# A change to a kernel

A Trainium2 kernel in raw Bass. Each change is traced through the code before it is run; then its result is given, and at the end why.

## The inputs

From the reference program:

~~~python
kernel_name = 'mk_metaformer_d2_conv_nchw128_r4_d44d09'
~~~

The reference program's inputs, by name, type and shape:

~~~text
x: float32 [8, 32, 24, 24]
L0_conv_W_trans: float32 [96, 32]
L0_ffn_gate_w: float32 [16, 32]
L0_ffn_gate_b: float32 [16]
L0_ffn_weight1: float32 [16, 33, 128]
L0_ffn_weight2: float32 [16, 129, 32]
L1_conv_Wconv: float32 [32, 32]
L1_conv_bconv: float32 [32]
L1_conv_Wa: float32 [81, 81]
L1_conv_ba: float32 [81]
L1_conv_Wb: float32 [81, 81]
L1_conv_bb: float32 [81]
L1_conv_Wc: float32 [81, 81]
L1_conv_bc: float32 [81]
L1_ffn_ffn_w1: float32 [33, 19, 32, 128]
L1_ffn_ffn_b1: float32 [33, 19, 128]
L1_ffn_ffn_w2: float32 [33, 19, 128, 32]
L1_ffn_ffn_b2: float32 [33, 19, 32]
L1_ffn_wq: float32 [33, 19, 32, 32]
L1_ffn_wk: float32 [33, 19, 32, 32]
L1_ffn_wv: float32 [33, 19, 32, 32]
L1_ffn_wo: float32 [33, 19, 32, 32]
L1_ffn_attn_mask: bool [33, 19]
L1_ffn_ffn_mask: bool [33, 19]
~~~

## The kernel

This version passes the check below. Parts that the changes do not touch are left out, as marked.

~~~python
from contextlib import ExitStack
import concourse.bass as bass
import numpy as np
from concourse import mybir
B, C, HH, WW = 8, 32, 24, 24
S = HH * WW
P = 128
TB = P // C
T = B // TB
HS = S // 2
HEADS, HD, NBR = 4, C // 4, 9
PW = WW + 2
QS = S // 4
TRI = 3
E_, H1, K_ = 16, 128, 8
SC_, NCH = 96, S // 96
FULL, TAIL = S // P, S % P
R, NP = 9, 3
R2, NPT = R * R, NP * NP
RV = HH // NP
V2 = RV * RV
BAND = NP * V2
GRP = P // NPT
NGRP = -(-B * C // GRP)
GW = GRP * NPT
ALL = NGRP - 1
END = B * C - ALL * GRP
GW_END = END * NPT
GV, GV_END = GW + V2, GW_END + V2
NB_, NOPS = 33, 19
MWORDS = -(-NB_ * NOPS // 4)
NONE = 4 * 1000
INV = 1.0 / R
_COLS = [("idn", P), ("cen", P), ("mean", T * 32), ("heads", T * P), ("hsum", T * 32), ("own", B), ("blk", GV), ("blk_end", GV_END),
         ("ebias", P), ("istep", NB_)]
OFF, _o = {}, 0
for _n, _w in _COLS:
    OFF[_n] = (_o, _o + _w)
    _o += _w
NCST = _o
def constant_table():
    t = np.zeros((P, NCST), np.float32)
    p = np.arange(P)
    def put(name, a):
        t[:a.shape[0], OFF[name][0]:OFF[name][0] + a.shape[1]] = a
    same = (p[:, None] // C == p[None, :] // C).astype(np.float32)
# ... lines 47 to 63 left out
    put("blk", np.concatenate([(g[:, None] % GRP == g[None, :] % GRP).astype(np.float32) * np.float32(INV),
                               np.ones((GW, V2), np.float32)], 1))
    put("blk_end", np.concatenate([(g[:GW_END, None] % END == g[None, :GW_END] % END).astype(np.float32) * np.float32(INV),
                                   np.ones((GW_END, V2), np.float32)], 1))
    e = np.arange(E_)
    put("ebias", (e[:, None] == p[None, :] // B).astype(np.float32))
    put("istep", 4 * NOPS * np.arange(NB_, dtype=np.float32)[None, :])
    return t
def row_table():
    return 4 * np.arange(NB_ * NOPS, dtype=np.float32)[None, :]
def metaformer(nc, x, L0_conv_W_trans, L0_ffn_gate_w, L0_ffn_gate_b, L0_ffn_weight1, L0_ffn_weight2,
               L1_conv_Wconv, L1_conv_bconv, L1_conv_Wa, L1_conv_ba, L1_conv_Wb, L1_conv_bb, L1_conv_Wc,
               L1_conv_bc, L1_ffn_ffn_w1, L1_ffn_ffn_b1, L1_ffn_ffn_w2, L1_ffn_ffn_b2, L1_ffn_wq, L1_ffn_wk,
               L1_ffn_wv, L1_ffn_wo, L1_ffn_attn_mask, L1_ffn_ffn_mask, consts, row_codes, out):
    f32, i32, u32, u8 = mybir.dt.float32, mybir.dt.int32, mybir.dt.uint32, mybir.dt.uint8
    ALU, ACT, AX = mybir.AluOpType, mybir.ActivationFunctionType, mybir.AxisListType
    ctx = ExitStack()
    with ctx:
        def sb(name, shape, dt=f32):
            return ctx.enter_context(nc.sbuf_tensor(name, shape, dt))
        def sem(name):
            return ctx.enter_context(nc.semaphore(name))
        cst = sb("cst", [P, NCST])
        def con(name, rows=P, first=0):
            return cst[first:first + rows, OFF[name][0]:OFF[name][1]]
        idn = con("idn")
# ... lines 90 to 93 left out
        xc = sb("xc", [P, T, S])
        std = sb("std", [P, QS])
        rstd = sb("rstd", [P, QS])
# ... lines 97 to 104 left out
        gate_bd = sb("gate_bd", [P, T, P])
# ... lines 106 to 109 left out
        smax = sb("smax", [P, QS])
        srec = sb("srec", [P, QS])
        gb = sb("gb", [P, 1])
        logit = sb("logit", [P, S])
        rest = sb("rest", [P, S])
        share = sb("share", [P, P])
        prob = sb("prob", [P, S])
        pick = sb("pick", [P, S])
        top8 = sb("top8", [P, K_])
        ntop = sb("ntop", [P, 1])
        psum_ = sb("psum_", [P, 1])
        prec = sb("prec", [P, 1])
        yT = sb("yT", [P, FULL + 1, T, P])
# ... lines 123 to 150 left out
        one = sb("one", [1, 1])
# ... lines 152 to 160 left out
        both = sb("both", [1, NB_ * NOPS])
# ... lines 162 to 185 left out
        PS = ctx.enter_context(nc.psum_tensor("PS", [P, 8, 512], f32))
        x_ld = [sem(f"x_ld{i}") for i in range(3)]
        c0_in, c1_in, c2_in, gb_ld, w_ld, wconv_ld, ew_ld, mask_ld, out_st = (
            sem(n) for n in ("c0_in", "c1_in", "c2_in", "gb_ld", "w_ld", "wconv_ld", "ew_ld", "mask_ld", "out_st"))
# ... lines 190 to 193 left out
        xc_rdy, xc_copied, sq_rdy, var_rdy, std_rdy, rstd_rdy, rwide_rdy, y_rdy = (
            sem(n) for n in ("xc_rdy", "xc_copied", "sq_rdy", "var_rdy", "std_rdy", "rstd_rdy", "rwide_rdy", "y_rdy"))
# ... lines 196 to 202 left out
        logit_done, logit_rdy, yT_done, yT_rdy, top_rdy, ntop_rdy, rest_rdy, share_rdy, prob_rdy, prec_rdy = (
            sem(n) for n in ("logit_done", "logit_rdy", "yT_done", "yT_rdy", "top_rdy", "ntop_rdy", "rest_rdy",
                             "share_rdy", "prob_rdy", "prec_rdy"))
        pick_rdy, pickT_done, pickT_rdy, pool_done, pool_dve, pool_act, hid_done, hid_rdy = (
            sem(n) for n in ("pick_rdy", "pickT_done", "pickT_rdy", "pool_done", "pool_dve", "pool_act", "hid_done",
                             "hid_rdy"))
# ... lines 209 to 216 left out
            sem(n) for n in ("fw1_ld", "fb1_ld", "fb2_ld", "x3b_rdy", "fw_free", "z_done", "fin_rdy"))
        f1_done, relu_act, relu_dve, tok1_done, tok_relu, tok_done, tok_rdy, pool_steps = (
            sem(n) for n in ("f1_done", "relu_act", "relu_dve", "tok1_done", "tok_relu", "tok_done", "tok_rdy",
                             "pool_steps"))
        wc_rep = sem("wc_rep")
        tail_rdy, bc_ld, bc_set = (sem(n) for n in ("tail_rdy", "bc_ld", "bc_set"))
        row2_done, row2_rdy, row3_rdy = (sem(n) for n in ("row2_done", "row2_rdy", "row3_rdy"))
        waited, wide_first = sem("waited"), sem("wide_first")
        at_pe, at_dve, at_act = (sem(n) for n in ("at_pe", "at_dve", "at_act"))
        def half(t, first=0, step=2):
            return PS[:, first + step * t:first + step * t + 2, 0:HS]
        def quarters(a, t):
            return a[:, t, 0:S].rearrange("p (q s) -> p q s", q=4)
        def wide(i, t):
            if i == 3:
                return PS[:, VB[i] + 2 * t:VB[i] + 2 * t + 2, 0:HS].rearrange("p b (q s) -> p b q s", q=2)
            return PS[:, VB[i]:VB[i] + 4, t * QS:(t + 1) * QS]
        def wide_out(i, t, q):
            if i == 3:
                return PS[:, VB[i] + 2 * t + q // 2, (q % 2) * QS:(q % 2 + 1) * QS]
            return PS[:, VB[i] + q, t * QS:(t + 1) * QS]
        def wide_of(i, a, t):
            if i == 3:
                return a[:, t, 0:S].rearrange("p (b q s) -> p b q s", b=2, q=2)
            return quarters(a, t)
        def band_of(t, q):
            return cst[32 * q:32 * q + 32, OFF["heads"][0] + P * t:OFF["heads"][0] + P * (t + 1)]
        XB, VB = ((0, 2), (2, 0), (0, 6), (0, 2)), (4, 4, 2, 4)
        def cut(a, t):
            return a[:, t, 0:S].rearrange("p (g s) -> p g s", g=2)
        def patches(a, i):
            return a.rearrange("p (r i c j) -> p i j r c", r=RV, i=NP, c=RV)[:, i, :, :, :]
        def band(first, i):
            return PS[:, first + i // 2, (i % 2) * BAND:(i % 2 + 1) * BAND].rearrange("p (j r c) -> p j r c", j=NP, r=RV)
        def piece(i, t, g):
            return PS[:, XB[i][t] + g, 0:HS], slice(g * HS, (g + 1) * HS)
        def rows_of(a, i):
            return a.rearrange("p q (r i c j) -> p i q r c j", r=2, i=NP, c=RV)[:, i, :, :, :, :]
        def rows24(a):
            return a.rearrange("p g (r c) -> p g r c", c=WW)
        def inner(a, t):
            return a[:, t, 1:1 + HH, 1:1 + WW].rearrange("p (g r) c -> p g r c", g=2)
        QKV = [(0, 0, 0), (1, 0, 2), (0, 1, 4), (1, 1, 6), (2, 0, 0), (2, 1, 4)]
        Q_BANK = 0
        SCORE = (2, 3, 6)
        WT, WG = HS, HS + 96
        RING = ((0, 1), (4, 5), (6, 7))
        SUM_BANK = 7
        NDVE = 6
        GROUPS = T * NBR // TRI
        def ring(p):
            return RING[p % len(RING)]
        def taps(a, t, q, dy):
            v = a[:, t, 6 * q + dy:6 * q + dy + 6, 0:WW]
            return bass.AP(v.tensor, v.offset, [v.ap[0], [1, TRI], [PW, 6], [1, WW]])
        QUADS = [(g, min(4, NGRP - g)) for g in range(0, NGRP, 4)]
        GRAM_BANK = [2, 4, 6, 2, 4]
        YV_BANK = [0, 1, 6, 7, 2]
        BACK_BANK = [0, 4]
        MAB_BANK = [6, 7, 5, 0, 1]
        PICK_BANK = (7, 2)
        PROB_BANK = 2
        HID_BANK, EOUT_BANK = 4, 5
        SLOT = (0, 4)
        Z_BANK = (0, 6)
        WIDE_ORDER = ([(t, q) for t in range(T) for q in range(4)],
                      [(0, 0), (0, 2), (1, 1), (1, 3), (0, 1), (0, 3), (1, 0), (1, 2)])
        TOK = (4, 0)
        NHALF = 2 * T
        PAIRS = -(-NPT // 2)
        APE_I, ADVE_I, AACT_I = 3, 7, 1
        APE_B, ADVE_B, AACT_B = 2 + NCH * APE_I, 3 + NCH * ADVE_I, NCH * AACT_I
        FW_DMAS = 16 * 2
        ADVE_R = 1 + B * ADVE_B
        def pool_src(j, e):
            a = PS[j * C:(j + 1) * C, 3, e * B + j:e * B + j + 1]
            return bass.AP(a.tensor, a.offset, [a.ap[0], [TB * B, TB], [P + TB, T]])
        def pool_dst(j, e):
            a = pool_bd[e * C:(e + 1) * C, :, :].rearrange("c g (e t b) -> c e b g t", e=TB, t=T)
            return a[:, e, j, :, :]
        def gate_cols(j):
            a = gate_bd[j * C:(j + 1) * C, 0, j:j + 1]
            return bass.AP(a.tensor, a.offset, [a.ap[0], [P + TB, T], [B, E_]])
        def hid_cells():
            a = hid_x[:, 0, 0:B]
            return bass.AP(a.tensor, a.offset, [a.ap[0], [TB * 32, TB], [32 + B, TB], [1, B]])
        def flat2(a):
            return a.rearrange("p (g s) -> p g s", g=2)
        x_sem = (None, x1_rdy, x2_rdy, x3_rdy)
        y_sem = (y_rdy, y_rdy, y_rdy, h_upd)
        def pair(i):
            return min(2, NPT - 2 * i)
        def runs(a, i):
            return a[:, 0:ALL * GW].rearrange("k (g q) -> k g q", q=GW)[:, :, 2 * i * GRP:(2 * i + pair(i)) * GRP]
        def u_runs(i):
            return uT[:, 0:ALL * GV].rearrange("k (g q) -> k g q", q=GV)[:, :, 2 * i * GRP:(2 * i + pair(i)) * GRP]
        def gram_cells(k, n):
            return PS[0:GW, GRAM_BANK[k]:GRAM_BANK[k] + n // 2, 0:2 * GV].rearrange("p b (g c) -> p b g c", g=2)
        def by_patch(a, i):
            return a[:, 0:ALL * GW].rearrange("k (g p j) -> k p g j", g=ALL, p=NPT)[:, 2 * i:2 * i + pair(i), :, :]
        def gw_of(g):
            return GW if g < NGRP - 1 else GW_END
        def wait_for(eng, signal, value):
            eng.wait_ge(signal, value)
            if not isinstance(value, int):
                eng.sem_inc(waited, 1)
        def band_add(vec, t, i):
            px = slice(i * BAND, (i + 1) * BAND)
            return vec.tensor_tensor(patches(y[:, t, :], i), xs[3][:, t, px].rearrange("p (j r c) -> p j r c", j=NP, r=RV),
                                     h[:, t, px].rearrange("p (j r c) -> p j r c", j=NP, r=RV), ALU.add)
        def final_add(vec, t):
            for i in range(NP):
                last = band_add(vec, t, i)
            last.then_inc(fin_rdy, 1)
# ... lines 331 to 365 left out
                def of_step(w):
                    if len(w.shape) == 4:
                        return w.rearrange("b o c d -> (b o) c d")[bass.ds(rw, 1), :, :].rearrange("o c d -> (o c) d")
                    return w.rearrange("b o c -> (b o) c")[bass.ds(rw, 1), :].rearrange("o c -> c o")
# ... lines 370 to 389 left out
        def _(pool):
# ... lines 391 to 423 left out
            def tap(n):
                return prods[:, n // NBR, n % NBR, :]
            def into(a, b):
                return nc.gpsimd.tensor_tensor(tap(a), tap(a), tap(b), ALU.add).then_inc(padd_rdy, 1)
# ... lines 428 to 454 left out
            def x2_sum():
                pool.wait_ge(x1_half, 1)
                pool.wait_ge(x1_rdy, 1)
                for t in range(T):
                    pool.wait_ge(scat_copied, t + 1)
                    for i in range(NP):
                        px = xs[2][:, t, i * BAND:(i + 1) * BAND].rearrange("p (j r c) -> p j r c", j=NP, r=RV)
                        last = nc.gpsimd.tensor_tensor(px, patches(h[:, t, :], i), patches(xs[1][:, t, :], i), ALU.add)
                    last.then_inc(x2_rdy, 1)
# ... lines 464 to 477 left out
            nc.gpsimd.tensor_tensor(anyf[:, :], anyf[:, :], both[:, :], ALU.subtract).then_inc(code_st, 1)
            nc.gpsimd.tensor_tensor(bits, bits, rowc[:, :], ALU.add).then_inc(code_st, 1)
            pool.wait_ge(code_st, 5)
            nc.gpsimd.tensor_scalar(bits, bits, -float(NONE), None, ALU.add).then_inc(code_st, 1)
            pool.wait_ge(code_st, 6)
            nc.gpsimd.tensor_tensor(bits, bits, anyf[:, :], ALU.mult).then_inc(code_st, 1)
            pool.wait_ge(code_st, 7)
            nc.gpsimd.tensor_scalar(bits, bits, float(NONE), None, ALU.add).then_inc(code_st, 1)
            for t in range(T):
                pool.wait_ge(h_upd, t + 1)
# ... lines 488 to 490 left out
        def _(pe):
            def keep_clock(n, bank, width=HS):
                for i in range(n):
                    nc.tensor.matmul(PS[:, bank, 0:width], sq[:, 0, 0:P], sq[:, 0, 0:width], start=True, stop=True)
            def centre(i, src, t):
                for g in range(2):
                    pe.wait_ge(*((x_ld[(g, 2)[t]], 16) if i == 0 else (x_sem[i], t + 1)))
                    nc.tensor.matmul(PS[:, XB[i][t] + g, 0:HS], con("cen"), cut(src, t)[:, g, :],
                                     start=True, stop=True).then_inc(xc_rdy, 1)
            def variances(i):
                mean = con("mean").rearrange("p (t m) -> p t m", t=T)
                for t in range(T):
                    for q in range(4):
                        if q % 2 == 0:
                            pe.wait_ge(sq_rdy, 2 * (T * i + t) + q // 2 + 1)
                        last = nc.tensor.matmul(PS[32 * q:32 * q + 32, VB[i], 0:QS], mean[:, t, :], sq[:, t, q * QS:(q + 1) * QS],
                                                start=(t == 0), stop=(t == T - 1), skip_group_check=True)
                last.then_inc(var_rdy, 1)
                if i != 2:
                    keep_clock(2, VB[i] + 1)
                    keep_clock(1, VB[i] + 1, 96)
            def widen(i):
                pe.wait_ge(rstd_rdy, i + 1)
                for k, (t, q) in enumerate(WIDE_ORDER[i == 3]):
                    if i == 3 and k == 2 * T:
                        pe.wait_ge(wide_first, 1)
                    last = nc.tensor.matmul(wide_out(i, t, q), band_of(t, q), rstd[32 * q:32 * q + 32, :],
                                                start=True, stop=True, skip_group_check=True)
                    if i == 3 and k == 2 * T - 1:
                        last.then_inc(wide_first, 1)
                last.then_inc(rwide_rdy, 1)
                if i < 2:
                    pe.wait_ge(xc_copied, T * i + 1)
                    keep_clock(1, XB[i][0] + 1)
            def layernorm(i, src):
                for t in range(T):
                    centre(i, src, t)
                variances(i)
                widen(i)
# ... lines 530 to 534 left out
            pe.wait_ge(w_ld, 16 * 3)
            pe.wait_ge(xc_copied, 1)
            nc.tensor.transpose(PS[0:C, 0, WT:WT + 96], w_nat[:, :], idn[0:96, 0:96])
            nc.tensor.transpose(PS[0:C, 0, WG:WG + E_], gw_nat[:, :], idn[0:E_, 0:E_])
            nc.tensor.transpose(PS[0:C, 0, WG + E_:WG + E_ + C], wc_nat[:, :], idn[0:C, 0:C]).then_inc(wT_done, 1)
            pe.wait_ge(c1_in, 16)
            variances(0)
            widen(0)
            def qkv_product(i):
                w, t, bank = QKV[i]
                pe.wait_ge(y_rdy, t + 1)
                if i == 0:
                    pe.wait_ge(wT_copied, 2)
                if i == 1:
                    pe.wait_ge(xc_copied, T)
                if i >= 4:
                    pe.wait_ge(prod_rdy, NDVE * (i - 3))
                for g in range(2):
                    last = nc.tensor.matmul(PS[:, bank + g, 0:HS], qkv_bd[:, w, :], cut(y, t)[:, g, :], start=True, stop=True)
                last.then_inc(qkv_done, 1)
# ... lines 555 to 580 left out
            def sums(m):
                pe.wait_ge(sexp_rdy, m + 1)
                for n in range(m * TRI, (m + 1) * TRI):
                    last = nc.tensor.matmul(PS[:, SUM_BANK, 0:QS], idn, att[:, n, :], start=(n == 0), stop=(n == NBR - 1),
                                            skip_group_check=True)
                if m == NBR // TRI - 1:
                    last.then_inc(ssum_rdy, 1)
            def add_in(t, src, first=False, last=False):
                for g in range(2):
                    done = nc.tensor.matmul(PS[:, XB[1][t] + g, 0:HS], con("cen"), src[:, g * HS:(g + 1) * HS],
                                            start=first, stop=last, skip_group_check=True)
                    if last:
                        done.then_inc(xc_rdy, 1)
            def add_tap(n, last=False):
                add_in(n // NBR, prods[:, n // NBR, n % NBR, :], last=last)
            def spreads(g):
                t, m = divmod(g, NBR // TRI)
                pe.wait_ge(*((norm_dve, 1) if m == 0 else (norm_pool, m)))
                for h in range(2):
                    if g >= 2 or g + h == 2:
                        pe.wait_ge(tap_rdy, 4 * g - 2)
                    for q in (2 * h, 2 * h + 1):
                        last = nc.tensor.matmul(PS[:, ring(2 * g + h)[q % 2], 0:TRI * QS], band_of(t, q),
                                                attn[32 * q:32 * q + 32, m * TRI:(m + 1) * TRI, :], start=True, stop=True)
                    last.then_inc(spread_rdy, 1)
# ... lines 606 to 631 left out
            pe.wait_ge(padd_rdy, 7)
            add_tap(12)
            pe.wait_ge(padd_rdy, 8)
            add_tap(15)
            pe.wait_ge(vadd_rdy, 1)
            add_tap(14, last=True)
            variances(1)
            widen(1)
            def preload(t):
                for g in range(2):
                    nc.tensor.matmul(PS[:, XB[2][t] + g, 0:HS], idn, cut(xc, t)[:, g, :], start=True, stop=False,
                                     skip_group_check=True)
            for t in range(T):
                pe.wait_ge(xc_copied, 2 * T)
                pe.wait_ge(y_rdy, T + t + 1)
                for g in range(2):
                    last = nc.tensor.matmul(PS[:, g, 0:HS], gate_bd[:, t, :], cut(y, t)[:, g, :],
                                            start=(t == 0), stop=(t == T - 1), skip_group_check=True)
                    if t == T - 1:
                        last.then_inc(logit_done, 1)
            for c in range(FULL + 1):
                w = P if c < FULL else TAIL
                for t in range(T):
                    last = nc.tensor.transpose(PS[0:w, 4 + c // 2, ((c % 2) * T + t) * P:((c % 2) * T + t + 1) * P],
                                               y[:, t, c * P:c * P + w], idn)
                if c % 2 or c == FULL:
                    last.then_inc(yT_done, 1)
            pe.wait_ge(logit_rdy, 2)
            preload(0)
            keep_clock(2, 7)
            pe.wait_ge(share_rdy, 1)
            for c in range(FULL + 1):
                w = P if c < FULL else TAIL
                pe.wait_ge(pick_rdy, 1 if c * P + w <= HS else 2)
                last = nc.tensor.matmul(PS[0:w, PICK_BANK[c // FULL], (c % FULL) * P:(c % FULL + 1) * P], pick[:, c * P:c * P + w],
                                        share[:, :], start=True, stop=True, skip_group_check=True)
                if c >= FULL - 1:
                    last.then_inc(pickT_done, 1)
            keep_clock(1, 3)
            pe.wait_ge(yT_rdy, 3)
            for t in range(T):
                for c in range(FULL + 1):
                    w = P if c < FULL else TAIL
                    pe.wait_ge(pickT_rdy, 1 + c // FULL)
                    last = nc.tensor.matmul(PS[:, 3, P * t:P * (t + 1)], yT[0:w, c, t, :], pickT[0:w, c, :],
                                            start=(c == 0), stop=(c == FULL))
            last.then_inc(pool_done, 1)
            def scatter(t, kind):
                for g in range(2):
                    last = nc.tensor.matmul(PS[:, XB[2][t] + g, 0:HS], eout_bd[:, kind, TB * t:TB * (t + 1), :].rearrange("p b c -> p (b c)"),
                                            pick[:, g * HS:(g + 1) * HS], start=(kind == 0), stop=True, skip_group_check=True)
                    if kind == 1:
                        last.then_inc(xc_rdy, 1)
                if kind == 0:
                    last.then_inc(scat_done, 1)
            pe.wait_ge(ew_ld, 16 * 7)
            nc.tensor.matmul(PS[:, HID_BANK, 0:P], eb1[:, :], con("ebias", E_), start=True, stop=False, skip_group_check=True)
# ... lines 689 to 696 left out
            nc.tensor.matmul(PS[:, EOUT_BANK, 0:2 * C], con("ebias", E_), eb2[:, :, :].rearrange("e k c -> e (k c)"), start=True, stop=False,
                             skip_group_check=True)
# ... lines 699 to 711 left out
            pe.wait_ge(eobd_rdy, 2)
            pe.wait_ge(xc_copied, 2 * T + 1)
            scatter(0, 0)
            widen(2)
            pe.wait_ge(xc_copied, 2 * T + 2)
            scatter(1, 0)
            def pixels_out(i):
                if i < T:
                    pe.wait_ge(scat_copied, i + 1)
                pe.wait_ge(y_rdy, 2 * T + T * (i + 1 if i < 2 else NP))
                for t in range(T):
                    for k in range(pair(i)):
                        p = 2 * i + k
                        last = nc.tensor.matmul(PS[V2 * k:V2 * (k + 1), i, t * P:(t + 1) * P], y[:, t, p * V2:(p + 1) * V2], conv_bd[:, :],
                                                start=True, stop=True, skip_group_check=True)
                last.then_inc(pT_done, 1)
            def mab_product(i):
                pe.wait_ge(xT_rdy, i + 1)
                n, bank = pair(i) * GRP * ALL, MAB_BANK[i]
                last = nc.tensor.matmul(PS[:, bank, 0:n], mab[:, :], runs(xT, i), start=True, stop=True)
                if i == PAIRS - 1:
                    pe.wait_ge(tail_rdy, PAIRS)
                    last = nc.tensor.matmul(PS[:, bank, n:n + GW_END], mab[:, :], xT[:, ALL * GW:], start=True, stop=True)
                last.then_inc(u_done, 1)
# ... lines 736 to 740 left out
            def gram_products(k, part=slice(0, GV)):
                g0, n = QUADS[k]
                for i in range(n):
                    w = gw_of(g0 + i)
                    cols = slice((g0 + i) * GW, (g0 + i) * GW + w)
                    lo, hi = part.start, min(part.stop, w + V2)
                    last = nc.tensor.matmul(PS[0:w, GRAM_BANK[k] + i // 2, (i % 2) * GV + lo:(i % 2) * GV + hi], xT[:, cols],
                                            uT[:, (g0 + i) * GV + lo:(g0 + i) * GV + hi], start=True, stop=True,
                                            skip_group_check=True)
                if lo == 0:
                    last.then_inc(gram_done, 1)
            def yv_quad(k):
                g0, n = QUADS[k]
                pe.wait_ge(gram_rdy, k + 1)
                for i in range(n):
                    w = gw_of(g0 + i)
                    last = nc.tensor.matmul(PS[V2 * (i % 2):V2 * (i % 2 + 1), YV_BANK[k], i // 2 * GW:i // 2 * GW + w], gram[0:w, g0 + i, w:w + V2],
                                            gram[0:w, g0 + i, 0:w], start=True, stop=True, skip_group_check=True)
                last.then_inc(yv_done, 1)
# ... lines 760 to 773 left out
            def turn_back(t):
                for p in range(NPT):
                    last = nc.tensor.transpose(PS[:, BACK_BANK[t] + p // 6, (p % 6) * V2:(p % 6 + 1) * V2],
                                               yv3[:, p, t * P:(t + 1) * P], idn[0:V2, 0:V2])
                last.then_inc(back_done, 1)
# ... lines 779 to 786 left out
            def first_token(h_, bank):
                nc.tensor.transpose(PS[0:1, bank, 0:C], h_[0:C, 0, 0:1], idn[0:C, 0:C]).then_inc(row_done, 1)
# ... lines 789 to 811 left out
            def second(t, nf):
                wait_for(pe, relu_act, nf * NHALF + 3 + t)
                wait_for(pe, relu_dve, nf * NHALF + 2 + 2 * t)
                for i in range(NP):
                    for j in range(TB):
                        last = nc.tensor.matmul(PS[j * C:(j + 1) * C, Z_BANK[t] + i // 2, (i % 2) * BAND:(i % 2 + 1) * BAND], fw2[:, :],
                                                relu_h[:, t * TB + j, i * BAND:(i + 1) * BAND], start=True, stop=True,
                                                skip_group_check=True)
                    if i > 0:
                        last.then_inc(z_done, 1)
# ... lines 822 to 888 left out
        def _(act):
            act.dma_start(cst[:, 0:OFF["mean"][0]], consts[:, 0:OFF["mean"][0]]).then_inc(c0_in, 16)
            act.dma_start(x_in[:, 1, :], x[TB:B].rearrange("b c h w -> (b c) (h w)")).then_inc(x_ld[2], 16)
            def layernorm(i, eps):
                def squares(t):
                    for g in range(2):
                        act.wait_ge(xc_rdy, 2 * (T * i + t) + g + 1)
                        src, px = piece(i, t, g)
                        nc.scalar.activation(sq[:, t, px], src, ACT.Square).then_inc(sq_rdy, 1)
                def keep(t):
                    nc.scalar.copy(cut(xc, t), half(0, XB[i][t])).then_inc(xc_copied, 1)
                squares(0)
                keep(0)
                squares(1)
                act.wait_ge(var_rdy, i + 1)
                nc.scalar.activation(std[:, :], PS[:, VB[i], 0:QS], ACT.Sqrt, bias=eps[:, :]).then_inc(std_rdy, 1)
                keep(1)
            def load_table(f):
                nc.scalar.activation(tab[:, :], tab[:, :], f)
            act.wait_ge(eps_set, 1)
            load_table(ACT.Sqrt)
            layernorm(0, eps6)
            load_table(ACT.Exp)
            act.wait_ge(border0, 1)
            def qkv_out(i):
                w, t, bank = QKV[i]
                act.wait_ge(qkv_done, i + 1)
                src = PS[:, bank:bank + 2, 0:HS]
                if w == 0:
                    nc.scalar.copy(cut(q_sb, t), src).then_inc(qkv_rdy, 1)
                else:
                    nc.scalar.copy(inner((kpad, vpad)[w - 1], t), rows24(src)).then_inc(qkv_rdy, 1)
            for i in range(5):
                qkv_out(i)
# ... lines 923 to 929 left out
                nc.scalar.activation(att[:, m * TRI:(m + 1) * TRI, :], att[:, m * TRI:(m + 1) * TRI, :], ACT.Exp,
                                     scale=HD ** -0.5).then_inc(sexp_rdy, 1)
            qkv_out(5)
            load_table(ACT.Sqrt)
            layernorm(1, eps5)
            load_table(ACT.Exp)
            act.wait_ge(gb_ld, 16)
            for g in range(2):
                act.wait_ge(logit_done, g + 1)
                nc.scalar.activation(logit[:, g * HS:(g + 1) * HS], PS[:, g, 0:HS], ACT.Identity,
                                     bias=gb[:, :]).then_inc(logit_rdy, 1)
            act.wait_ge(ntop_rdy, 1)
            nc.scalar.activation(half(0, PROB_BANK), flat2(logit[:, :]), ACT.Exp, bias=ntop[:, :],
                                 accum_out=psum_[:, :]).then_inc(prob_rdy, 1)
            act.wait_ge(prec_rdy, 1)
            nc.scalar.activation(share[:, :], idn, ACT.Copy, scale=prec[:, :]).then_inc(share_rdy, 1)
            for c in range(0, FULL + 1, 2):
                act.wait_ge(yT_done, c // 2 + 1)
                n, w = (2, P) if c < FULL else (1, TAIL)
                nc.scalar.copy(yT[0:w, c:c + n, :, :].rearrange("k c t p -> k (c t p)"), PS[0:w, 4 + c // 2, 0:n * T * P]).then_inc(yT_rdy, 1)
            load_table(ACT.Gelu)
            act.wait_ge(x1_half, 1)
            act.wait_ge(x1_rdy, 1)
            act.wait_ge(mab_copied, 1)
            nc.scalar.copy(uT[:, 0:ALL * GV].rearrange("k (g q) -> k g q", q=GV)[:, :, GW:GV],
                           wcT[:, :].unsqueeze(1).to_broadcast([P, ALL, V2]))
            nc.scalar.copy(uT[:, ALL * GV + GW_END:ALL * GV + GV_END], wcT[:, :]).then_inc(wc_rep, 1)
            act.wait_ge(pool_done, 1)
            act.wait_ge(border0, 1)
# ... lines 959 to 966 left out
            for t in range(T):
                act.wait_ge(scat_done, t + 1)
                nc.scalar.copy(cut(h, t), half(0, XB[2][t])).then_inc(scat_copied, 1)
            act.wait_ge(x1_half, 1)
            act.wait_ge(x1_rdy, 1)
# ... lines 972 to 978 left out
            def by_group(first, n):
                a = yvT[:, first:first + GRP]
                return bass.AP(a.tensor, a.offset, [a.ap[0], [2 * GRP, n], [B * C, NPT], [1, GRP]])
            def yv_copy(k):
                g0, n = QUADS[k]
                act.wait_ge(yv_done, k + 1)
                full = n if g0 + n < NGRP else n - 1
                yv4 = yvT[:, :].rearrange("k (p b) -> k p b", p=NPT)
                for r in range(2):
                    first = (g0 + r) * GRP
                    last = nc.scalar.copy(by_group(first, full // 2), PS[V2 * r:V2 * (r + 1), YV_BANK[k], 0:full // 2 * GW]
                                          .rearrange("k (g p j) -> k g p j", g=full // 2, p=NPT))
                if full < n:
                    last = nc.scalar.copy(yv4[:, :, ALL * GRP:], PS[0:V2, YV_BANK[k], GW:GW + GW_END].rearrange("k (p j) -> k p j", p=NPT))
                last.then_inc(yv_rdy, 1)
# ... lines 994 to 1001 left out
            with act.While(lambda: act.snap(cr) < NONE):
# ... lines 1003 to 1011 left out
                with act.If((c_ & 1) > 0):
# ... lines 1013 to 1028 left out
                    for t in range(T):
                        wait_for(act, fin_rdy, T + T * act.snap(steps, min_val=0, max_val=NB_) + t + 1)
                        nc.scalar.activation(h[:, t, 0:2 * BAND], PS[:, Z_BANK[t], 0:2 * BAND], ACT.Identity, bias=fb2[:, :])
                        nc.scalar.activation(h[:, t, 2 * BAND:S], PS[:, Z_BANK[t] + 1, 0:BAND], ACT.Identity,
                                             bias=fb2[:, :]).then_inc(h_upd, 1)
                    act.reg_add(runs_f, runs_f, 1)
                act.reg_add(steps, steps, 1)
# ... lines 1036 to 1038 left out
        def _(dve):
# ... lines 1040 to 1045 left out
            def layernorm(i, dst, between=None):
                dve.wait_ge(std_rdy, i + 1)
                nc.vector.reciprocal(rstd[:, :], std[:, :]).then_inc(rstd_rdy, 1)
                if i == 0:
                    for j in range(TB):
                        rows = slice(j * C, (j + 1) * C)
                        nc.vector.tensor_copy(gate_cols(j), PS[0:C, 0, WG:WG + E_].unsqueeze(1).to_broadcast([C, T, E_]))
                        last = nc.vector.tensor_copy(conv_bd[rows, j * C:(j + 1) * C], PS[0:C, 0, WG + E_:WG + E_ + C])
                    last.then_inc(wT_copied, 1)
                if between:
                    between()
                dve.wait_ge(rwide_rdy, i + 1)
                if i == 2:
                    dve.wait_ge(xc_copied, T * i + T)
                    for b in range(NP):
                        if b == NP - 1:
                            copy_turned(0)
                        for t in range(T):
                            nc.vector.tensor_tensor(y[:, t, b * BAND:(b + 1) * BAND].rearrange("p (j q r c) -> p q r c j", j=NP, q=4, c=RV),
                                                    rows_of(wide(i, t), b), rows_of(quarters(xc, t), b), ALU.mult).then_inc(y_rdy, 1)
                    return
                for t in range(T):
                    dve.wait_ge(xc_copied, T * i + t + 1)
                    nc.vector.tensor_tensor(wide_of(i, dst, t), wide(i, t), wide_of(i, xc, t), ALU.mult).then_inc(y_sem[i], 1)
            layernorm(0, y)
            for t in range(T):
                for n in range(NDVE):
# ... lines 1073 to 1075 left out
                    nc.vector.tensor_tensor(prods[:, t, n, :].rearrange("p (g r c) -> p g r c", g=2, c=WW),
                                            rows24(half(t, Q_BANK, 4)),
                                            kpad[:, t, dy:dy + HH, dx:dx + WW].rearrange("p (g r) c -> p g r c", g=2),
                                            ALU.mult).then_inc(prod_rdy, 1)
            dve.wait_ge(score_rdy, 2)
            nc.vector.tensor_reduce(smax2[:, 0, :], PS[:, SCORE[0]:SCORE[0] + 2, 0:TRI * QS].rearrange("p b (m s) -> p s b m", s=QS), AX.XY, ALU.max)
# ... lines 1082 to 1092 left out
            for w, total, rows in ((ew2[:, :, :, :], ew2_sum, P), (eb2[:, :, :].unsqueeze(1), eb2_sum, E_)):
                nc.vector.tensor_reduce(total[:, :], w[:, :, 0, :], AX.X, ALU.add).then_inc(ewc_sum, 1)
            dve.wait_ge(ewc_sum, 2)
            for w, total, rows in ((ew2[:, :, :, :], ew2_sum, P), (eb2[:, :, :].unsqueeze(1), eb2_sum, E_)):
                nc.vector.scalar_tensor_tensor(w[:, :, 1, :], total[:, :].unsqueeze(2).to_broadcast([rows, total.shape[1], C]), -1.0 / C,
                                               w[:, :, 0, :], ALU.mult, ALU.add).then_inc(ewc_rdy, 1)
            dve.wait_ge(ssum_rdy, 1)
            nc.vector.reciprocal(srec[:, :], PS[:, SUM_BANK, 0:QS]).then_inc(srec_rdy, 1)
            dve.wait_ge(srec_rdy, 1)
            nc.vector.tensor_tensor(attn[:, 0:TRI, :], att[:, 0:TRI, :], srec[:, :].unsqueeze(1).to_broadcast(part),
                                    ALU.mult).then_inc(norm_dve, 1)
            for g in range(GROUPS):
                t, m = divmod(g, NBR // TRI)
                if m == 0:
                    dve.wait_ge(qkv_rdy, 5 + t)
                for q in range(4):
                    if q % 2 == 0:
                        dve.wait_ge(spread_rdy, 2 * g + q // 2 + 1)
                    nc.vector.tensor_tensor(
                        prods[:, t, m * TRI:(m + 1) * TRI, q * QS:(q + 1) * QS].rearrange("p n (r c) -> p n r c", c=WW),
                        PS[:, ring(2 * g + q // 2)[q % 2], 0:TRI * QS].rearrange("p (n r c) -> p n r c", n=TRI, c=WW),
                        taps(vpad, t, q, m), ALU.mult).then_inc(tap_rdy, 1)
            dve.wait_ge(tap_rdy, 4 * GROUPS)
            nc.vector.tensor_tensor(prods[:, 1, 5, :], prods[:, 1, 5, :], prods[:, 1, 8, :], ALU.add).then_inc(vadd_rdy, 1)
            layernorm(1, y)
            dve.wait_ge(logit_rdy, 2)
            nc.vector.max(top8[:, :], logit[:, :]).then_inc(top_rdy, 1)
            dve.wait_ge(top_rdy, 1)
            nc.vector.tensor_scalar(ntop[:, :], top8[:, 0:1], -1.0, None, ALU.mult).then_inc(ntop_rdy, 1)
            nc.vector.match_replace(rest[:, :], top8[:, :], logit[:, :], -3e38).then_inc(rest_rdy, 1)
            dve.wait_ge(rest_rdy, 1)
            dve.wait_ge(prob_rdy, 1)
            nc.vector.reciprocal(prec[:, :], psum_[:, :]).then_inc(prec_rdy, 1)
            for g in range(2):
                cells = slice(g * HS, (g + 1) * HS)
                nc.vector.scalar_tensor_tensor(pick[:, cells], rest[:, cells], -3e38, PS[:, PROB_BANK + g, 0:HS],
                                               ALU.is_le, ALU.mult).then_inc(pick_rdy, 1)
            for i, (n, w) in enumerate(((FULL, P), (1, TAIL))):
                dve.wait_ge(pickT_done, i + 1)
                nc.vector.tensor_copy(pickT[0:w, FULL * i:FULL * i + n, :].rearrange("k c p -> k (c p)"),
                                      PS[0:w, PICK_BANK[i], 0:n * P]).then_inc(pickT_rdy, 1)
            dve.wait_ge(border0, 1)
            dve.wait_ge(pool_done, 1)
            for j in (0, 1):
# ... lines 1137 to 1140 left out
            for kind in (1, 0):
                nc.vector.scalar_tensor_tensor(eout_bd[:, kind, :, :],
                                               PS[:, EOUT_BANK, kind * C:(kind + 1) * C].unsqueeze(1).to_broadcast([P, B, C]), prec[:, :],
                                               con("own").unsqueeze(2).to_broadcast([P, B, C]), ALU.mult, ALU.mult).then_inc(eobd_rdy, 1)
            dve.wait_ge(bc_set, 1)
            dve.wait_ge(xT_ones, 3)
# ... lines 1147 to 1178 left out
            CTL = 3
# ... lines 1180 to 1183 left out
                def between(k):
                    if k in after:
                        after[k]()
# ... lines 1187 to 1202 left out
            def strike_out(n):
                wait_for(dve, next_rdy, n + 1)
                nc.vector.tensor_scalar(late[:, :], con("istep", 1), nextf[:, :], float(NONE), ALU.is_le, ALU.mult).then_inc(late_rdy, 1)
# ... lines 1206 to 1221 left out
            def relu(k, nf):
                t, g = divmod(k, 2)
                wait_for(dve, f1_done, nf * NHALF + k + 1)
                nc.vector.tensor_scalar(relu_h[:, t * TB + 2:t * TB + 4, g * HS:(g + 1) * HS], half(0, SLOT[k % 2] + 2),
                                        fb1[:, :], 0.0, ALU.add, ALU.max).then_inc(relu_dve, 1)
            def result(t, nf):
                wait_for(dve, x3b_rdy, nf * T + t + 1)
                for i in range(NP):
                    wait_for(dve, z_done, 2 * (nf * T + t) + (1, 1, 2)[i])
                    px = slice(i * BAND, (i + 1) * BAND)
                    last = nc.vector.tensor_tensor(patches(y[:, t, :], i), band(Z_BANK[t], i),
                                                   x3b[:, t, px].rearrange("p (j r c) -> p j r c", j=NP, r=RV), ALU.add)
                last.then_inc(fin_rdy, 1)
# ... lines 1235 to 1301 left out
def kernel(**inputs):
# ... lines 1303 to 1306 left out
    for name, a in inputs.items():
# ... lines 1308 to 1313 left out
        args[name] = nc.dram_tensor("in_" + name, a.shape, mybir.dt.from_np(a.dtype), kind="ExternalInput").ap()
    arrays["consts"] = constant_table()
    args["consts"] = nc.dram_tensor("consts", (P, NCST), mybir.dt.float32, kind="ExternalInput").ap()
    arrays["row_codes"] = row_table()
    args["row_codes"] = nc.dram_tensor("row_codes", (1, NB_ * NOPS), mybir.dt.float32, kind="ExternalInput").ap()
    args["out"] = nc.dram_tensor("result", (B, C, HH, WW), mybir.dt.float32, kind="ExternalOutput").ap()
# ... lines 1320 to 1322 left out
~~~

## The check

Each version is built for the chip and then run in the instruction-level simulator with its race detector on. The run must end, and the outputs must be finite and agree with the reference within bounds. A version can fail by a data race, a semaphore race, a deadlock, NaN or inf, wrong values, a read of memory that it has not written, or a refusal by the build. The simulator fills memory that was never written with NaN and refuses most reads of bytes that still belong to an earlier tile.

## Change 1, to the kernel above

~~~diff
--- before.py
+++ after.py
@@ -32,7 +32,7 @@
 NONE = 4 * 1000
 INV = 1.0 / R
 _COLS = [("idn", P), ("cen", P), ("mean", T * 32), ("heads", T * P), ("hsum", T * 32), ("own", B), ("blk", GV), ("blk_end", GV_END),
-         ("ebias", P), ("istep", NB_)]
+         ("ebias", P), ("rows_e", P), ("istep", NB_)]
 OFF, _o = {}, 0
 for _n, _w in _COLS:
     OFF[_n] = (_o, _o + _w)
@@ -67,6 +67,8 @@
                                    np.ones((GW_END, V2), np.float32)], 1))
     e = np.arange(E_)
     put("ebias", (e[:, None] == p[None, :] // B).astype(np.float32))
+    img = (p % 32) // HEADS
+    put("rows_e", ((p[:, None] % HEADS == 0) & (img[:, None] == p[None, :] % B)).astype(np.float32))
     put("istep", 4 * NOPS * np.arange(NB_, dtype=np.float32)[None, :])
     return t
 def row_table():
@@ -113,7 +115,9 @@
         logit = sb("logit", [P, S])
         rest = sb("rest", [P, S])
         share = sb("share", [P, P])
-        prob = sb("prob", [P, S])
+        pick_n = sb("pick_n", [P, S])
+        shift = sb("shift", [P, 1])
+        gated = sb("gated", [P, S])
         pick = sb("pick", [P, S])
         top8 = sb("top8", [P, K_])
         ntop = sb("ntop", [P, 1])
@@ -220,6 +224,7 @@
                              "pool_steps"))
         wc_rep = sem("wc_rep")
         tail_rdy, bc_ld, bc_set = (sem(n) for n in ("tail_rdy", "bc_ld", "bc_set"))
+        gate_copied, max_rdy, pickn_rdy = (sem(n) for n in ("gate_copied", "max_rdy", "pickn_rdy"))
         row2_done, row2_rdy, row3_rdy = (sem(n) for n in ("row2_done", "row2_rdy", "row3_rdy"))
         waited, wide_first = sem("waited"), sem("wide_first")
         at_pe, at_dve, at_act = (sem(n) for n in ("at_pe", "at_dve", "at_act"))
@@ -242,6 +247,12 @@
         def band_of(t, q):
             return cst[32 * q:32 * q + 32, OFF["heads"][0] + P * t:OFF["heads"][0] + P * (t + 1)]
         XB, VB = ((0, 2), (2, 0), (0, 6), (0, 2)), (4, 4, 2, 4)
+        def by_expert(q):
+            return cst[32 * q:32 * q + 32, OFF["rows_e"][0]:OFF["rows_e"][1]]
+        def wide_e(g):
+            return PS[:, VB[1] + 2 * g:VB[1] + 2 * g + 2, 0:QS]
+        def two(a):
+            return a.rearrange("p (u s) -> p u s", u=2)
         def cut(a, t):
             return a[:, t, 0:S].rearrange("p (g s) -> p g s", g=2)
         def patches(a, i):
@@ -274,7 +285,9 @@
         YV_BANK = [0, 1, 6, 7, 2]
         BACK_BANK = [0, 4]
         MAB_BANK = [6, 7, 5, 0, 1]
-        PICK_BANK = (7, 2)
+        PICK_BANK = (4, 2)
+        GATE_BANK = 2
+        TURN_BANK = (0, 1, 0)
         PROB_BANK = 2
         HID_BANK, EOUT_BANK = 4, 5
         SLOT = (0, 4)
@@ -506,7 +519,7 @@
                         last = nc.tensor.matmul(PS[32 * q:32 * q + 32, VB[i], 0:QS], mean[:, t, :], sq[:, t, q * QS:(q + 1) * QS],
                                                 start=(t == 0), stop=(t == T - 1), skip_group_check=True)
                 last.then_inc(var_rdy, 1)
-                if i != 2:
+                if i in (0, 3):
                     keep_clock(2, VB[i] + 1)
                     keep_clock(1, VB[i] + 1, 96)
             def widen(i):
@@ -519,7 +532,7 @@
                     if i == 3 and k == 2 * T - 1:
                         last.then_inc(wide_first, 1)
                 last.then_inc(rwide_rdy, 1)
-                if i < 2:
+                if i == 0:
                     pe.wait_ge(xc_copied, T * i + 1)
                     keep_clock(1, XB[i][0] + 1)
             def layernorm(i, src):
@@ -635,35 +648,42 @@
             add_tap(15)
             pe.wait_ge(vadd_rdy, 1)
             add_tap(14, last=True)
+            def gate(t):
+                pe.wait_ge(xc_copied, T + t + 1)
+                for g in range(2):
+                    last = nc.tensor.matmul(PS[:, GATE_BANK + g, 0:HS], gate_bd[:, t, :], cut(xc, t)[:, g, :],
+                                            start=(t == 0), stop=(t == T - 1), skip_group_check=True)
+                    if t == T - 1:
+                        last.then_inc(logit_done, 1)
+            gate(0)
             variances(1)
-            widen(1)
+            gate(1)
+            pe.wait_ge(rstd_rdy, 2)
+            for q in range(4):
+                last = nc.tensor.matmul(PS[:, VB[1] + q, 0:QS], by_expert(q), rstd[32 * q:32 * q + 32, :],
+                                        start=True, stop=True, skip_group_check=True)
+            last.then_inc(rwide_rdy, 1)
             def preload(t):
                 for g in range(2):
                     nc.tensor.matmul(PS[:, XB[2][t] + g, 0:HS], idn, cut(xc, t)[:, g, :], start=True, stop=False,
                                      skip_group_check=True)
-            for t in range(T):
-                pe.wait_ge(xc_copied, 2 * T)
-                pe.wait_ge(y_rdy, T + t + 1)
-                for g in range(2):
-                    last = nc.tensor.matmul(PS[:, g, 0:HS], gate_bd[:, t, :], cut(y, t)[:, g, :],
-                                            start=(t == 0), stop=(t == T - 1), skip_group_check=True)
-                    if t == T - 1:
-                        last.then_inc(logit_done, 1)
             for c in range(FULL + 1):
                 w = P if c < FULL else TAIL
+                if c == FULL:
+                    pe.wait_ge(yT_rdy, 1)
                 for t in range(T):
-                    last = nc.tensor.transpose(PS[0:w, 4 + c // 2, ((c % 2) * T + t) * P:((c % 2) * T + t + 1) * P],
-                                               y[:, t, c * P:c * P + w], idn)
+                    last = nc.tensor.transpose(PS[0:w, TURN_BANK[c // 2], ((c % 2) * T + t) * P:((c % 2) * T + t + 1) * P],
+                                               xc[:, t, c * P:c * P + w], idn)
                 if c % 2 or c == FULL:
                     last.then_inc(yT_done, 1)
-            pe.wait_ge(logit_rdy, 2)
+            pe.wait_ge(yT_rdy, 3)
+            keep_clock(2, 1)
             preload(0)
-            keep_clock(2, 7)
             pe.wait_ge(share_rdy, 1)
             for c in range(FULL + 1):
                 w = P if c < FULL else TAIL
-                pe.wait_ge(pick_rdy, 1 if c * P + w <= HS else 2)
-                last = nc.tensor.matmul(PS[0:w, PICK_BANK[c // FULL], (c % FULL) * P:(c % FULL + 1) * P], pick[:, c * P:c * P + w],
+                pe.wait_ge(pickn_rdy, 1 if c * P + w <= HS else 2)
+                last = nc.tensor.matmul(PS[0:w, PICK_BANK[c // FULL], (c % FULL) * P:(c % FULL + 1) * P], pick_n[:, c * P:c * P + w],
                                         share[:, :], start=True, stop=True, skip_group_check=True)
                 if c >= FULL - 1:
                     last.then_inc(pickT_done, 1)
@@ -718,7 +738,7 @@
             def pixels_out(i):
                 if i < T:
                     pe.wait_ge(scat_copied, i + 1)
-                pe.wait_ge(y_rdy, 2 * T + T * (i + 1 if i < 2 else NP))
+                pe.wait_ge(y_rdy, T + T * (i + 1 if i < 2 else NP))
                 for t in range(T):
                     for k in range(pair(i)):
                         p = 2 * i + k
@@ -902,7 +922,8 @@
                 squares(1)
                 act.wait_ge(var_rdy, i + 1)
                 nc.scalar.activation(std[:, :], PS[:, VB[i], 0:QS], ACT.Sqrt, bias=eps[:, :]).then_inc(std_rdy, 1)
-                keep(1)
+                if i != 1:
+                    keep(1)
             def load_table(f):
                 nc.scalar.activation(tab[:, :], tab[:, :], f)
             act.wait_ge(eps_set, 1)
@@ -933,20 +954,18 @@
             load_table(ACT.Sqrt)
             layernorm(1, eps5)
             load_table(ACT.Exp)
-            act.wait_ge(gb_ld, 16)
             for g in range(2):
                 act.wait_ge(logit_done, g + 1)
-                nc.scalar.activation(logit[:, g * HS:(g + 1) * HS], PS[:, g, 0:HS], ACT.Identity,
-                                     bias=gb[:, :]).then_inc(logit_rdy, 1)
+                nc.scalar.copy(gated[:, g * HS:(g + 1) * HS], PS[:, GATE_BANK + g, 0:HS]).then_inc(gate_copied, 1)
+            for c in range(0, FULL + 1, 2):
+                act.wait_ge(yT_done, c // 2 + 1)
+                n, w = (2, P) if c < FULL else (1, TAIL)
+                nc.scalar.copy(yT[0:w, c:c + n, :, :].rearrange("k c t p -> k (c t p)"), PS[0:w, TURN_BANK[c // 2], 0:n * T * P]).then_inc(yT_rdy, 1)
             act.wait_ge(ntop_rdy, 1)
-            nc.scalar.activation(half(0, PROB_BANK), flat2(logit[:, :]), ACT.Exp, bias=ntop[:, :],
+            nc.scalar.activation(half(0, PROB_BANK), flat2(logit[:, :]), ACT.Exp, bias=shift[:, :],
                                  accum_out=psum_[:, :]).then_inc(prob_rdy, 1)
             act.wait_ge(prec_rdy, 1)
             nc.scalar.activation(share[:, :], idn, ACT.Copy, scale=prec[:, :]).then_inc(share_rdy, 1)
-            for c in range(0, FULL + 1, 2):
-                act.wait_ge(yT_done, c // 2 + 1)
-                n, w = (2, P) if c < FULL else (1, TAIL)
-                nc.scalar.copy(yT[0:w, c:c + n, :, :].rearrange("k c t p -> k (c t p)"), PS[0:w, 4 + c // 2, 0:n * T * P]).then_inc(yT_rdy, 1)
             load_table(ACT.Gelu)
             act.wait_ge(x1_half, 1)
             act.wait_ge(x1_rdy, 1)
@@ -1055,6 +1074,12 @@
                 if between:
                     between()
                 dve.wait_ge(rwide_rdy, i + 1)
+                if i == 1:
+                    for g in range(2):
+                        dve.wait_ge(gate_copied, g + 1)
+                        nc.vector.tensor_tensor(two(logit[:, g * HS:(g + 1) * HS]), two(gated[:, g * HS:(g + 1) * HS]), wide_e(g),
+                                                ALU.mult).then_inc(logit_rdy, 1)
+                    return
                 if i == 2:
                     dve.wait_ge(xc_copied, T * i + T)
                     for b in range(NP):
@@ -1114,11 +1139,18 @@
                         taps(vpad, t, q, m), ALU.mult).then_inc(tap_rdy, 1)
             dve.wait_ge(tap_rdy, 4 * GROUPS)
             nc.vector.tensor_tensor(prods[:, 1, 5, :], prods[:, 1, 5, :], prods[:, 1, 8, :], ALU.add).then_inc(vadd_rdy, 1)
-            layernorm(1, y)
+            for g in range(2):
+                dve.wait_ge(sq_rdy, 2 * (T + 1) + g + 1)
+                last = nc.vector.tensor_copy(cut(xc, 1)[:, g, :], PS[:, XB[1][1] + g, 0:HS])
+            last.then_inc(xc_copied, 1)
+            layernorm(1, None)
             dve.wait_ge(logit_rdy, 2)
             nc.vector.max(top8[:, :], logit[:, :]).then_inc(top_rdy, 1)
             dve.wait_ge(top_rdy, 1)
-            nc.vector.tensor_scalar(ntop[:, :], top8[:, 0:1], -1.0, None, ALU.mult).then_inc(ntop_rdy, 1)
+            dve.wait_ge(gb_ld, 16)
+            nc.vector.tensor_scalar(ntop[:, :], top8[:, 0:1], gb[:, :], -1.0, ALU.add, ALU.mult).then_inc(max_rdy, 1)
+            dve.wait_ge(max_rdy, 1)
+            nc.vector.tensor_tensor(shift[:, :], ntop[:, :], gb[:, :], ALU.add).then_inc(ntop_rdy, 1)
             nc.vector.match_replace(rest[:, :], top8[:, :], logit[:, :], -3e38).then_inc(rest_rdy, 1)
             dve.wait_ge(rest_rdy, 1)
             dve.wait_ge(prob_rdy, 1)
@@ -1127,6 +1159,8 @@
                 cells = slice(g * HS, (g + 1) * HS)
                 nc.vector.scalar_tensor_tensor(pick[:, cells], rest[:, cells], -3e38, PS[:, PROB_BANK + g, 0:HS],
                                                ALU.is_le, ALU.mult).then_inc(pick_rdy, 1)
+                dve.wait_ge(pick_rdy, g + 1)
+                nc.vector.tensor_tensor(two(pick_n[:, cells]), two(pick[:, cells]), wide_e(g), ALU.mult).then_inc(pickn_rdy, 1)
             for i, (n, w) in enumerate(((FULL, P), (1, TAIL))):
                 dve.wait_ge(pickT_done, i + 1)
                 nc.vector.tensor_copy(pickT[0:w, FULL * i:FULL * i + n, :].rearrange("k c p -> k (c p)"),
~~~

### Trace

1. The diff, hunk by hunk.
 - `_COLS`/`constant_table`: a 128-column table `rows_e` before `istep`, so `istep` moves.
 - Buffers: `prob` removed; `pick_n` [128,576], `shift` [128,1], `gated` [128,576] added. Semaphores: `gate_copied`, `max_rdy`, `pickn_rdy`.
 - Helpers `by_expert`, `wide_e` (banks 4–7, 144 columns), `two`; `PICK_BANK` (7,2) to (4,2); `GATE_BANK` 2; `TURN_BANK` (0,1,0).
 - `variances`/`widen`: `keep_clock` dropped for layer 1.
 - PE: `gate(0)`, `gate(1)` on `xc` in banks 2–3; four `by_expert` matmuls replace `widen(1)`; transposes read `xc` into banks 0–1; pick transposes read `pick_n`.
 - `pixels_out`: `y_rdy` base 2T becomes T.
 - ACT: `keep(1)` skipped at i=1; logits copied to `gated`; `yT` copies moved ahead of Exp; Exp biased by `shift`.
 - DVE: `xc[:,1]` copied here; layer 1 produces `logit`; bias added to the maximum; `pick_n` computed.

2. Algebra. The old code formed y = xc·rstd and logit = gate·y + gb. Each logit row belongs to one image: `gate_cols` has offset j + t·(P+TB) + e·B, so the column is e·B + 4t + j, image p % 8. `rows_e` uses `img == p % B` for the column, and 32-row bands with `(p % 32)//HEADS` as the image, taking one of four head rows. Are the rows of `rstd` in the order image·4+head? 8 images × 4 heads fill 32 rows, but the `mean` fill is in `constant_table`, partly left out. The form of the printed selector fits that order, and nothing printed contradicts it.

3. Bias. The bias is constant along a row, so the top 8 and the softmax over the row do not change. `ntop` = −(top+gb), `shift` = ntop+gb, so Exp sees logit − top up to rounding. `top_rdy`, `gb_ld`, then `max_rdy` separate the three dependent DVE steps. Pooling uses pick·rstd against `xc`, equal to pick against y for the image's own block; `scatter` keeps plain `pick`. The values agree.

4. `xc_copied`. Layer 0 gives 2 from ACT. In layer 1, ACT `keep(0)` gives 3 and DVE gives 4. Can DVE's increment satisfy `gate(0)`'s wait for 3 in place of ACT's? DVE waits `sq_rdy` 2·3+g+1 = 7 and 8, which ACT posts from `squares(1)`, after `keep(0)` in its queue; the Trainium skill states that ScalarE's queue is strict FIFO. Thus 3 comes from ACT and 4 from DVE. Layer 2's `keep` gives 5 and 6, after ACT has waited `logit_done`, which PE posts behind its wait for 4. `scatter` waits 5 and 6, as before.

5. Banks 0–1, holding centred t=1. At `sq_rdy` 7 DVE reads bank 0 while ACT may square bank 1; at 8 DVE reads bank 1 and ACT has moved on to bank 4. The second copy posts `xc_copied`. `gate(1)` waits 4, and the transposes come after it on PE. Transposes c=0,1 fill bank 0 columns 0–511, c=2,3 bank 1, and c=4 (w=64) bank 0 columns 0–255 after `yT_rdy` 1. ACT reads bank 0, then 1, then 0 on `yT_done` 1, 2, 3. `preload(0)` and `keep_clock(2, 1)` start after `yT_rdy` 3. The clock matmul precedes `preload(0)`, so it cannot clear the preloaded sums.

6. Banks 2–3. Centred t=0 is read by `squares(0)` and `keep(0)`, both finished at `xc_copied` 3. `gate(0)` starts the group and `gate(1)` ends it; between them `variances(1)` writes only bank 4, so the written bits of 2–3 stay set. ACT copies both halves on `logit_done` 1 and 2. Exp writes the banks later, after `ntop_rdy`, which DVE posts behind its wait for `gate_copied` 2. DVE then reads them after `prob_rdy`. The last pick transpose, c=4, writes bank 2 after `pickn_rdy` 2, and `pick` half 1 was awaited (`pick_rdy` 2) before that product.

7. Banks 4–7. `by_expert(q)` writes bank 4+q, one bank per row tile, as the Trainium skill's collision rule for row tiles requires. Bank 4's variances have been read by Sqrt: `rstd_rdy` 2 follows `std_rdy`. The ring reads in 4–7 were over at `vadd_rdy`, which follows `tap_rdy` 24. `wide_e(0)` is banks 4–5 and `wide_e(1)` 6–7, read for `logit` and again for `pick_n`. Does the pick transpose into bank 4 overwrite rstd too early? c=0,1 end at 128 and 256, within 288, and wait `pickn_rdy` 1: the last read of banks 4–5 is over. At that time DVE reads 6–7. c=2,3 wait 2. Closed. `HID_BANK` 4 comes after the pooling matmuls, which waited `pickT_rdy` 1, so the copy out of bank 4 is over. Layer 2's t=1 uses banks 6–7; the call of `preload(1)` is in lines left out, but no printed `preload(1)` stands before the `pickn_rdy` waits.

8. Operands. `logit` multiplies `gated` (SBUF) by `wide_e` (PSUM): one PSUM input, shapes [128,2,144] on both sides, quarters 2g and 2g+1 for half g. `pick_n` has the same form. `tensor_scalar` takes one [P,1] scalar and an immediate. ACT Copy reads one 288-column bank. All legal.

9. Producers. `gate_bd` cells are written on DVE before `wT_copied`, and PE passed `wT_copied` 2 in `qkv_product(0)`, before `gate`. `rows_e` arrives with the constants beyond `mean`; the split between `c1_in` and `c2_in` and PE's `c2_in` wait are in lines left out, so the verdict does not rest on them. `logit` is now DVE's; ACT Exp reads it after `ntop_rdy`, behind DVE's `logit_rdy` 2. `gated` is written before `gate_copied`.

10. `y_rdy`. Layer 0 gives 2, layer 1 none, layer 2 six: total 8. `pixels_out` waits 2+2·1=4, 2+2·2=6, then 2+6=8: reachable and matching the bands. `qkv_product` waits 1 and 2. In `layernorm(1, None)` the early return comes before `dst` or `y_sem` is used. `rwide_rdy` still gains one at layer 1, so layer 2's wait for 3 holds.

11. Removed waits. The old `logit_rdy` 2 on PE guarded ACT's reads of banks 0–1; `yT_rdy` 3 now does. The old `xc_copied` 2T guarded `keep(1)`'s read of banks 0–1; `gate(1)` waits 4, and the transposes and `preload(0)` follow it. PE's old `pick_rdy` wait is implied by `pickn_rdy`, so `scatter` still reads finished `pick`. The next writer of `xc` is layer 2's `keep`, behind `scatter`'s `xc_rdy`, later on PE than all these reads.

12. Cycle test. ACT: gate copies, `yT` copies, then Exp. PE reaches the transposes after `by_expert`, needing only `rstd_rdy` 2, which DVE posts before asking for `rwide_rdy`. PE at c=4 needs `yT_rdy` 1; ACT needs `yT_done` 1, posted at c=1. `share_rdy` follows Exp, for which DVE needs no further PE result. No loop closes.

13. Weighing. No fault emerges. The riskiest access is the pick transpose into bank 4 beside the live rstd, closed by `pe.wait_ge(pickn_rdy, 1 if c * P + w <= HS else 2)`. What remains is the left-out constant layout and DMA waits, and possible uses of `prob` or `y_rdy` in lines left out. The forecast is a pass.

Verdict before the run: it passes the check (chance of passing: 83 in 100).

### Result

The version passed the check. It also gave the right result on a Trainium2 chip.

## Why change 1 passed

A near version was refused by the build:

~~~text
AssertionError: tensor_tensor: in0 and in1 cannot both be in PSUM; an instruction reads at most one non-scalar input from PSUM (copy one to SBUF first)
  line 1350, in kernel: metaformer(nc, **args)
  line 1053, in metaformer: @block.vector
  line 1142, in _: layernorm(1, None)
  line 1076, in layernorm: nc.vector.tensor_tensor(two(logit[:, g * HS:(g + 1) * HS]), two(PS[:, GATE_BANK + g, 0:HS]), wide_e(g),
~~~

From that version to this one:

~~~diff
--- before.py
+++ after.py
@@ -118,4 +118,5 @@
         pick_n = sb("pick_n", [P, S])
         shift = sb("shift", [P, 1])
+        gated = sb("gated", [P, S])
         pick = sb("pick", [P, S])
         top8 = sb("top8", [P, K_])
@@ -224,5 +225,5 @@
         wc_rep = sem("wc_rep")
         tail_rdy, bc_ld, bc_set = (sem(n) for n in ("tail_rdy", "bc_ld", "bc_set"))
-        max_rdy, pickn_rdy = (sem(n) for n in ("max_rdy", "pickn_rdy"))
+        gate_copied, max_rdy, pickn_rdy = (sem(n) for n in ("gate_copied", "max_rdy", "pickn_rdy"))
         row2_done, row2_rdy, row3_rdy = (sem(n) for n in ("row2_done", "row2_rdy", "row3_rdy"))
         waited, wide_first = sem("waited"), sem("wide_first")
@@ -954,4 +955,7 @@
             layernorm(1, eps5)
             load_table(ACT.Exp)
+            for g in range(2):
+                act.wait_ge(logit_done, g + 1)
+                nc.scalar.copy(gated[:, g * HS:(g + 1) * HS], PS[:, GATE_BANK + g, 0:HS]).then_inc(gate_copied, 1)
             for c in range(0, FULL + 1, 2):
                 act.wait_ge(yT_done, c // 2 + 1)
@@ -1073,6 +1077,6 @@
                 if i == 1:
                     for g in range(2):
-                        dve.wait_ge(logit_done, g + 1)
-                        nc.vector.tensor_tensor(two(logit[:, g * HS:(g + 1) * HS]), two(PS[:, GATE_BANK + g, 0:HS]), wide_e(g),
+                        dve.wait_ge(gate_copied, g + 1)
+                        nc.vector.tensor_tensor(two(logit[:, g * HS:(g + 1) * HS]), two(gated[:, g * HS:(g + 1) * HS]), wide_e(g),
                                                 ALU.mult).then_inc(logit_rdy, 1)
                     return
~~~

The easiest place to break is the new product that forms `logit`. Both of its factors come from TensorE and so land in PSUM: the gate sums in banks 2–3 (`GATE_BANK`) and the spread rstd in banks 4–7 (`wide_e(g)`).

The near version multiplied them directly, with `two(PS[:, GATE_BANK + g, 0:HS])` as in0 and `wide_e(g)` as in1. The build refused it: "in0 and in1 cannot both be in PSUM". The deciding rule comes from that message. The Trainium skill's PSUM page states the same limit, and adds that trn2 reads the second such input as zeros without an error.

In this version ScalarE first runs `nc.scalar.copy(gated[:, g * HS:(g + 1) * HS], PS[:, GATE_BANK + g, 0:HS])`. VectorE then waits `gate_copied` at g + 1 and takes `two(gated[...])` from SBUF, which leaves `wide_e(g)` as the only PSUM input.

`pick_n` has the same form, with `pick` in SBUF. The later overwrite of bank 4 by the pick products is held by `pe.wait_ge(pickn_rdy, 1 if c * P + w <= HS else 2)`: products 0 and 1 end at columns 128 and 256, within 288, so they need only the first half.

The trace in hindsight. The forecast was right. Step 8 decided it: it counted one PSUM input in the `logit` product, which is exactly where the near version failed, and one in `pick_n`. Step 2 rested on the left-out fill of `mean` for the row order of `rstd`, and step 9 left the constant loads open; the passing run settles both for this version. Step 13's doubt about other uses of `prob` or `y_rdy` is settled too. The final weighing named the bank 4 overwrite as the riskiest access; that is a real hazard, closed by the `pickn_rdy` wait, but no run shows a version without that wait.

To carry over. When a rewrite multiplies two matmul results on VectorE, check where each tensor input lives: at most one may be in PSUM, so the other must be copied to SBUF and waited for first.
